# A change to a kernel

A Trainium2 kernel in Tile for eight cores. Each change is traced through the code before it is run; then its result is given, and at the end why.

## The inputs

From the reference program:

~~~python
kernel_name = 'mk_prb_d1_jaxref_r8_2d1c0c'
~~~

The reference program's inputs, by name, type and shape, before any split over the cores:

~~~text
L0_attn_x: bfloat16 [32, 256, 128]
L0_attn_wq: bfloat16 [16, 128, 8]
L0_attn_bq: bfloat16 [16, 1, 8]
L0_attn_wk: bfloat16 [16, 128, 8]
L0_attn_bk: bfloat16 [16, 1, 8]
L0_attn_wv: bfloat16 [16, 128, 8]
L0_attn_bv: bfloat16 [16, 1, 8]
L0_attn_wo: bfloat16 [128, 128]
L0_attn_bo: bfloat16 [128]
L0_ffn_W_r: bfloat16 [128, 128]
L0_ffn_W_k: bfloat16 [128, 128]
L0_ffn_W_v: bfloat16 [128, 128]
L0_ffn_mu_r: bfloat16 [128]
L0_ffn_mu_k: bfloat16 [128]
~~~

## The kernel

This version passes the check below.

~~~python
import numpy as np
import concourse.bass as bass
from concourse import mybir
from concourse.libnrt import (
    PhysicalAddress,
    get_dma_mask_from_physical,
    logical_to_physical_core_id,
)
F32 = mybir.dt.float32
BF16 = mybir.dt.bfloat16
ACT = mybir.ActivationFunctionType
ALU = mybir.AluOpType
ENG = mybir.EngineType
B, S, C, H, E = 4, 256, 128, 16, 8
EPS = 1e-5
SCALE = 1.0 / float(np.sqrt(E))
UNIT = 3
SAFE = 80.0 * float(np.sqrt(E))
AVN = 80
AVW = H * (E + 1) + AVN - (E + 1)
def input_shard_spec():
    return {"L0_attn_x": (("core_a", "core_b", "hbm"), None, None)}
def kernel(tc, ins, outs):
    nc = tc.nc
    out = outs[0]
    V, G, A, T, SY = nc.vector, nc.gpsimd, nc.scalar, nc.tensor, nc.sync
    const = tc.alloc_tile_pool(name="const", bufs=1)
    work = tc.alloc_tile_pool(name="work", bufs=1)
    slow = tc.alloc_tile_pool(name="slow", bufs=1)
    ppool = tc.alloc_tile_pool(name="ppool", bufs=6)
    ps_s = tc.alloc_tile_pool(name="ps_s", bufs=1, space=bass.MemoryType.PSUM)
    ps_av = tc.alloc_tile_pool(name="ps_av", bufs=1, space=bass.MemoryType.PSUM)
    ps_m = tc.alloc_tile_pool(name="ps_m", bufs=1, space=bass.MemoryType.PSUM)
    def ct(shape, dt, name):
        return const.tile(shape, dt, name=name)
    x_sb = [ct([128, 2, C], BF16, f"x{b}") for b in range(B)]
    xv = ins["L0_attn_x"].rearrange("b (p j) c -> b p j c", j=2)
    w, raw, mu = {}, {}, {}
    xqv = ins["L0_attn_x"].rearrange("b (j p o) c -> b o p j c", o=2, j=2)
    def load_x(eng, b):
        if b < B - 1:
            eng.dma_start(out=x_sb[b][:], in_=xv[b])
        else:
            for o in range(2):
                eng.dma_start(out=x_sb[b][64 * o:64 * o + 64, :, :], in_=xqv[b, o])
    def load_w(eng, n):
        w[n] = ct([128, H, E], BF16, n)
        eng.dma_start(out=w[n][:], in_=ins["L0_attn_" + n].rearrange("h d e -> d h e"))
    bkq = ct([128, 2], BF16, "bkq")
    def load_bias(eng, n):
        c = "kq".index(n[1])
        eng.dma_start(out=bkq[:, c:c + 1], in_=ins["L0_attn_" + n].rearrange("h o e -> (h e) o"))
    bvB = ct([128, H * E], BF16, "bvB")
    def load_raw(eng, n, k):
        raw[n] = ct([128, 128], BF16, "raw_" + n)
        eng.dma_start(out=raw[n][:], in_=ins[k][:, :])
    def load_mu(eng, n):
        mu[n] = ct([128, 1], BF16, "mu" + n)
        eng.dma_start(out=mu[n][:], in_=ins["L0_ffn_mu_" + n].rearrange("(c o) -> c o", o=1))
    pat = np.zeros((128, 4), np.float32)
    for p in range(128):
        pat[p, (p % 32) // 8] = 1.0
    mask = ct([128, 4], F32, "mask")
    mh = nc.inline_tensor(pat)
    boB = ct([128, 128], BF16, "boB")
    load_x(SY, 0)
    load_w(A, "wk")
    load_w(SY, "wq")
    SY.dma_start(out=mask[:], in_=mh[:, :])
    load_bias(SY, "bq")
    load_bias(SY, "bk")
    load_x(SY, 1)
    load_w(SY, "wv")
    SY.dma_start(out=bvB[:], in_=ins["L0_attn_bv"].rearrange("h o e -> o (h e)").broadcast_to([128, H * E]))
    load_raw(SY, "wo", "L0_attn_wo")
    load_raw(SY, "wr", "L0_ffn_W_r")
    load_raw(SY, "wkf", "L0_ffn_W_k")
    load_raw(SY, "wvf", "L0_ffn_W_v")
    load_mu(SY, "r")
    load_mu(SY, "k")
    SY.dma_start(out=boB[:], in_=ins["L0_attn_bo"].rearrange("(o c) -> o c", o=1).broadcast_to([128, 128]))
    load_x(SY, 2)
    load_x(SY, 3)
    ident = ct([128, 128], BF16, "ident")
    G.memset(ident[:], 0.0)
    G.affine_select(out=ident[:], in_=ident[:], compare_op=ALU.not_equal, fill=1.0,
                    base=0, pattern=[[-1, 128]], channel_multiplier=1)
    zeros = ct([128, 256], BF16, "zeros")
    V.memset(zeros[:], 0.0)
    mhalf = ct([128, 2], F32, "mhalf")
    V.memset(mhalf[:], -0.5)
    warm = ct([1, 2], F32, "warm")
    ones = ct([1, 2], F32, "ones")
    V.memset(ones[:], 1.0)
    eps = ct([128, 1], F32, "eps")
    V.memset(eps[:], EPS)
    blk = ct([128, H], BF16, "blk")
    G.memset(blk[:], 1.0)
    G.affine_select(out=blk[:], in_=blk[:], compare_op=ALU.is_ge, fill=0.0,
                    base=0, pattern=[[-E, H]], channel_multiplier=1)
    G.affine_select(out=blk[:], in_=blk[:], compare_op=ALU.is_ge, fill=0.0,
                    base=E - 1, pattern=[[E, H]], channel_multiplier=-1)
    one = ct([128, 1], BF16, "one")
    V.memset(one[:], 1.0)
    e_col = ct([128, 1], F32, "e_col")
    V.memset(e_col[:], float(np.exp(SCALE)))
    xnT = [ct([128, 2, 130], BF16, f"xnT{b}") for b in range(B)]
    vflat = [ct([128, H * (E + 1) + AVW], BF16, f"vaug{b}") for b in range(B)]
    vaug = [t[:, 0:2 * H * (E + 1)].rearrange("p (t h e) -> p t h e", t=2, e=E + 1) for t in vflat]
    for b in range(B):
        V.memset(xnT[b][:, 1, 0:2], 0.0)
        V.memset(vaug[b][:, :, :, E:E + 1], 1.0)
        V.memset(vflat[b][:, 2 * H * (E + 1):], 0.0)
    def cur(b, j):
        return xnT[b][:, j, 2:130]
    xpT = ct([128, 2, 128], BF16, "xpT")
    G.memset(xpT[:, 0, 0:1], 0.0)
    def last_prev():
        x = both(B - 1)
        G.tensor_copy(out=xpT[:, :, 64:128], in_=x[:, :, 0:64])
        G.tensor_copy(out=xpT[:, :, 1:64], in_=x[:, :, 64:127])
        G.tensor_copy(out=xpT[:, 1, 0:1], in_=x[:, 0, 127:128])
    def prev(b, j):
        if b == B - 1:
            return xpT[:, j, :]
        return xnT[b][:, 0, 2:130] if j else xnT[b][:, 1, 1:129]
    def both(b):
        return xnT[b][:, :, 2:130]
    def misc(shape, dt=F32):
        return ps_m.tile(shape, dt, name="misc", tag="misc")
    bkm = ct([128, 1], F32, "bkm")
    xns, mvs, rstds, sts = {}, {}, {}, {}
    def ln_stats(b, j):
        if b not in sts:
            sts[b] = work.tile([128, 2, 6], F32, name=f"st{b}")
        V.bn_stats(out=sts[b][:, j, :], in_=x_sb[b][:, j, :])
    def ln_rstd(b):
        mvs[b] = work.tile([128, 2, 2], F32, name=f"mv{b}")
        rstds[b] = work.tile([128, 2], F32, name=f"rstd{b}")
        if b == 0:
            std = [work.tile([128, 1], F32, name=f"std{j}") for j in range(2)]
            for j in range(2):
                V.bn_aggr(out=mvs[b][:, j, :], in_=sts[b][:, j, :])
                A.activation(std[j][:], mvs[b][:, j, 1:2], ACT.Sqrt, bias=eps[:])
            A.activation(warm[:], ones[:], ACT.Exp)
            for j in range(2):
                V.reciprocal(out=rstds[b][:, j:j + 1], in_=std[j][:])
            return
        for j in range(2):
            V.bn_aggr(out=mvs[b][:, j, :], in_=sts[b][:, j, :])
        ve = work.tile([128, 2], F32, name=f"ve{b}")
        V.tensor_scalar(out=ve[:], in0=mvs[b][:, :, 1], scalar1=EPS, scalar2=None, op0=ALU.add)
        G.tensor_tensor(out=rstds[b][:], in0=ve[:], in1=mhalf[:], op=ALU.pow)
    def ln_xn(b):
        xns[b] = work.tile([128, 2, C], BF16, name=f"xn{b}")
        for j in range(2):
            V.tensor_scalar(out=xns[b][:, j, :], in0=x_sb[b][:, j, :], scalar1=mvs[b][:, j, 0:1],
                            scalar2=rstds[b][:, j:j + 1], op0=ALU.subtract, op1=ALU.mult)
    def ln(b):
        for j in range(2):
            ln_stats(b, j)
        ln_rstd(b)
    def half16(ps, n):
        return ps[:, 256 * n:256 * n + 256].bitcast(BF16).rearrange("p (a c) -> p a c", a=4)
    def xT(b, extra=(), names=(), o=None):
        bank = misc([128, 512])
        xp = half16(bank, 0)
        for j in range(2):
            T.transpose(xp[:, j, :], xns[b][:, j, :], ident[:])
        for n, (ab, j) in enumerate(extra):
            T.transpose(xp[:, 2 + n, :], atts[ab][:, j, :, :].rearrange("p h e -> p (h e)"), ident[:])
        weights_mm(xp[:, 2:4, :], names)
        po = bank[:, 256:512].rearrange("p (j d) -> p j d", j=2)
        if o is not None:
            o_mm(po, o)
        V.tensor_copy(out=both(b), in_=xp[:, 0:2, :])
        if b == B - 1:
            last_prev()
        if extra:
            keep_attT(xp[:, 2:2 + len(extra), :], extra)
        weights_out(xp[:, 2:4, :], names)
        if o is not None:
            o_out(po, o)
    def keep_attT(ps, which):
        t = work.tile([128, len(which), 128], BF16, name="attT{}{}".format(*which[0]))
        V.tensor_copy(out=t[:], in_=ps)
        kept.append(t)
        for n, key in enumerate(which):
            attTs[key] = t[:, n, :]
    kqs, qT, kT, qm = {}, {}, {}, {}
    def flat(n):
        return w[n][:].rearrange("c h e -> c (h e)")
    def qk(b):
        ps = misc([128, 2, 256])
        pk, pq = ps[:, 0, :], ps[:, 1, :]
        kqs[b] = work.tile([128, 2, 256], BF16, name=f"kq{b}")
        kT[b], qT[b] = kqs[b][:, 0, :], kqs[b][:, 1, :]
        qm[b] = work.tile([128, 4, 256], BF16, name=f"qm{b}")
        if b == 0:
            pqs = [ps_banks("pq", 2)[:, 0, 0:128], ps_av.tile([128, 128], F32, name="pq1", tag="av")[:]]
            pk_all = ps_banks("pk", 1)[:, 0, 0:256]
            for j in range(2):
                at = slice(128 * j, 128 * j + 128)
                T.matmul(pk[:, at], wkm[:].rearrange("c h e -> c (h e)"), cur(b, j), start=True, stop=True)
                T.matmul(pqs[j], flat("wq"), cur(b, j), start=True, stop=True)
            A.activation(km0[:], pk, ACT.Identity, bias=bkm[:])
            for j in range(2):
                V.tensor_scalar(out=qT[b][:, 128 * j:128 * j + 128], in0=pqs[j], scalar1=bkq[:, 1:2], scalar2=None, op0=ALU.add)
            T.matmul(pk_all, flat("wk"), both(b), start=True, stop=True)
            V.tensor_scalar(out=kT[b], in0=pk_all, scalar1=bkq[:, 0:1], scalar2=None, op0=ALU.add)
        else:
            T.matmul(pk, flat("wk"), both(b), start=True, stop=True)
            T.matmul(pq, flat("wq"), both(b), start=True, stop=True)
            V.tensor_tensor(out=kqs[b][:], in0=ps[:], in1=bkq[:].rearrange("p (n o) -> p n o", o=1).broadcast_to([128, 2, 256]),
                            op=ALU.add)
    mask_b = ct([128, 4, 256], BF16, "mask_b")
    wkm, km0 = ct([128, H, E], BF16, "wkm"), ct([128, 256], BF16, "km0")
    G.memset(wkm[:], 0.0)
    G.tensor_copy(out=wkm[:].rearrange("c (g i) e -> c g i e", i=4)[:, :, 0, :],
                  in_=w["wk"][:].rearrange("c (g i) e -> c g i e", i=4)[:, :, 0, :])
    def masked(b, variants=(1, 2, 3)):
        if b:
            V.tensor_tensor(out=qm[b][:], in0=mask_b[:], in1=qT[b].rearrange("p (o s) -> p o s", o=1).broadcast_to([128, 4, 256]),
                            op=ALU.mult)
        else:
            for i in variants:
                V.tensor_scalar(out=qm[b][:, i, :], in0=qT[b], scalar1=mask[:, i:i + 1], scalar2=None, op0=ALU.mult)
    def fill(n):
        ps = misc([128, 256])
        for _ in range(n):
            T.matmul(ps[:], zeros[:, 0:128], zeros[:], start=True, stop=True)
    sq, attTs, kept, avs, pts, pend = {}, {}, [], {}, {}, []
    def squares(b):
        sq[b] = work.tile([128, 2, 256], BF16, name=f"sq{b}")
        G.tensor_tensor(out=sq[b][:], in0=kqs[b][:], in1=kqs[b][:], op=ALU.mult)
    HH = H // 2
    def shifted_attention():
        k_all, q_all = (nc.dram_tensor(n, [B, 128, 256], BF16) for n in ("k_all", "q_all"))
        v_all = nc.dram_tensor("v_all", [B, 2, 2, 128, HH * (E + 1)], BF16)
        for b in range(B):
            G.dma_start(out=q_all[b, :, :], in_=qT[b])
            G.dma_start(out=k_all[b, :, :], in_=kT[b])
            att = slow.tile([128, 2, H, E], BF16, name="satt")
            for c in range(2):
                qs = slow.tile([128, 2, 64], BF16, name="qs")
                for j in range(2):
                    G.dma_start(out=qs[:, j, :], in_=q_all[b, 64 * c:64 * c + 64, 128 * j:128 * j + 128].rearrange("c s -> s c"))
                G.dma_start(out=v_all[b, c, :, :, :].rearrange("t p f -> p t f"),
                            in_=vaug[b][:, :, HH * c:HH * c + HH, :].rearrange("p t h e -> p t (h e)"))
                kb = slow.tile([128, HH, E, 256], BF16, name="skb", tag="all")
                G.dma_start(out=kb[:].rearrange("p h e t -> p (h e t)"),
                            in_=k_all[b, 64 * c:64 * c + 64, :].rearrange("(o r) t -> o (r t)", o=1).broadcast_to([128, 64 * 256]))
                sc = slow.tile([128, 2, HH, 256], F32, name="ssc")
                for j in range(2):
                    q4 = qs[:, j, :].rearrange("p (h o e) -> p h o e", h=HH, o=1)
                    for t in range(2):
                        pr = slow.tile([128, HH, 128, E], F32, name="spr", tag="prod")
                        G.tensor_tensor(out=pr[:], in0=kb[:, :, :, 128 * t:128 * t + 128].rearrange("p h e t -> p h t e"),
                                        in1=q4.broadcast_to([128, HH, 128, E]), op=ALU.mult)
                        V.tensor_reduce(out=sc[:, j, :, 128 * t:128 * t + 128], in_=pr[:], op=ALU.add,
                                        axis=mybir.AxisListType.X)
                vb = slow.tile([128, 256, HH, E + 1], BF16, name="svb", tag="all")
                G.dma_start(out=vb[:].rearrange("p t h e -> p (t h e)"),
                            in_=v_all[b, c, :, :, :].rearrange("(o t) p f -> o (t p f)", o=1).broadcast_to([128, 256 * HH * (E + 1)]))
                for j in range(2):
                    top = slow.tile([128, HH, 1], F32, name="stop")
                    V.tensor_reduce(out=top[:, :, 0], in_=sc[:, j, :, :], op=ALU.max, axis=mybir.AxisListType.X)
                    V.tensor_tensor(out=sc[:, j, :, :], in0=sc[:, j, :, :], in1=top[:].broadcast_to([128, HH, 256]), op=ALU.subtract)
                    p = slow.tile([128, HH, 1, 256], BF16, name="sp")
                    G.tensor_tensor(out=p[:, :, 0, :], in0=e_col[:].rearrange("p (o u) -> p o u", o=1).broadcast_to([128, HH, 256]),
                                    in1=sc[:, j, :, :], op=ALU.pow)
                    pv = slow.tile([128, HH, E + 1, 256], BF16, name="spv", tag="prod")
                    G.tensor_tensor(out=pv[:], in0=p[:].broadcast_to([128, HH, E + 1, 256]),
                                    in1=vb[:].rearrange("p t h e -> p h e t"), op=ALU.mult)
                    av = slow.tile([128, HH, E + 1], F32, name="sav")
                    V.tensor_reduce(out=av[:], in_=pv[:], op=ALU.add, axis=mybir.AxisListType.X)
                    rden = slow.tile([128, HH, 1], F32, name="srden")
                    V.reciprocal(out=rden[:], in_=av[:, :, E:E + 1])
                    V.tensor_tensor(out=att[:, j, HH * c:HH * c + HH, :], in0=av[:, :, 0:E],
                                    in1=rden[:].broadcast_to([128, HH, E]), op=ALU.mult)
            to = base[b] if b in base else xbs[b]
            for c in range(2):
                wb = slow.tile([128, 64, 128], BF16, name="swb", tag="all")
                G.dma_start(out=wb[:].rearrange("p d c -> p (d c)"), in_=ins["L0_attn_wo"][64 * c:64 * c + 64, :].rearrange(
                    "(o d) c -> o (d c)", o=1).broadcast_to([128, 64 * 128]))
                for j in range(2):
                    pr = slow.tile([128, 64, 128], F32, name="swr", tag="prod")
                    G.tensor_tensor(out=pr[:], in0=wb[:], in1=att[:, j, :, :].rearrange("p (o h) e -> p o (h e)", o=1).broadcast_to(
                        [128, 64, 128]), op=ALU.mult)
                    po = slow.tile([128, 64], F32, name="spo")
                    V.tensor_reduce(out=po[:], in_=pr[:], op=ALU.add, axis=mybir.AxisListType.X)
                    V.tensor_tensor(out=to[:, j, 64 * c:64 * c + 64], in0=po[:], in1=to[:, j, 64 * c:64 * c + 64], op=ALU.add)
    def fall_back(k, sp):
        shifted_attention()
        for t in kept:
            V.memset(t[:], 0.0)
        left = {b for b in range(B) if (b, 0) not in attTs}
        for b in left:
            V.memset(qm[b][:], 0.0)
            V.memset(vaug[b][:, :, :, 0:E], 0.0)
            V.memset(atts[b][:], 0.0)
            if b in avs:
                V.memset(avs[b][:], 0.0)
                for st in range(2):
                    V.memset(avs[b][:, st, 0:H * (E + 1)].rearrange("p (h e) -> p h e", e=E + 1)[:, :, E:E + 1], 1.0)
        V.memset(sp[:], 0.0)
        for u in {id(t): t for n, bk, t in pend + [(0, 0, pts[u]) for u in range(k - 1, k + 2)]}.values():
            V.memset(u[:], 1.0)
    th = {}
    def v_mm(ps, b):
        for j in range(2):
            T.matmul(ps[:, j, :], both(b)[:, j, :], flat("wv"), start=True, stop=True)
    def v_out(ps, b):
        V.tensor_tensor(out=vaug[b][:, :, :, 0:E], in0=ps.rearrange("p j (h e) -> p j h e", e=E),
                        in1=bvB[:].rearrange("p (o h e) -> p o h e", o=1, e=E).broadcast_to([128, 2, H, E]), op=ALU.add)
    def r_mm(ps, b):
        for j in range(2):
            T.matmul(ps[:, j, :], cur(b, j), wT["wr", 0][:], start=True, stop=False)
            T.matmul(ps[:, j, :], prev(b, j), wT["wr", 1][:], start=False, stop=True)
    def gates(bs):
        ps = misc([128, 2, 2, 128])
        for n, b in enumerate(bs):
            r_mm(ps[:, n, :, :], b)
        t = work.tile([128, 2, 2, 128], BF16, name=f"th{bs[0]}")
        A.activation(t[:], ps[:], ACT.Tanh, scale=0.5)
        for n, b in enumerate(bs):
            th[b] = t[:, n, :, :]
    def k_mm(ps, b):
        for j in range(2):
            T.matmul(ps[:, j, :], wT["wkf", 0][:], cur(b, j), start=True, stop=False)
            T.matmul(ps[:, j, :], wT["wkf", 1][:], prev(b, j), start=False, stop=True)
    def k_out(ps, b):
        kr = work.tile([128, 2, 128], BF16, name=f"kr{b}")
        V.tensor_scalar(out=kr[:], in0=ps, scalar1=0.0, scalar2=None, op0=ALU.max)
        kas[b] = work.tile([128, 2, 128], BF16, name=f"ka{b}")
        G.tensor_tensor(out=kas[b][:], in0=kr[:], in1=kr[:], op=ALU.mult)
    def o_mm(ps, b):
        for j in range(2):
            T.matmul(ps[:, j, :], kas[b][:, j, :], wT["wvf"][:], start=True, stop=True)
    def o_out(ps, b):
        t1s[b] = work.tile([128, 2, 128], F32, name=f"t1{b}")
        V.scalar_tensor_tensor(out=t1s[b][:], in0=th[b], scalar=1.0, in1=ps, op0=ALU.add, op1=ALU.mult)
        if b < B - 1:
            add_base(b, G if b < B - 2 else V)
    def add_base(b, eng):
        base[b] = work.tile([128, 2, 128], F32, name=f"base{b}")
        eng.tensor_tensor(out=base[b][:], in0=t1s[b][:], in1=xbs[b][:], op=ALU.add)
    def n_mm(ps, _):
        for b in range(B):
            for c in range(4):
                T.matmul(ps.rearrange("p a (c h) -> p (a c) h", h=H)[:, 4 * b + c, :],
                         sq[b][:].rearrange("e n s -> e (n s)")[:, 128 * c:128 * c + 128], blk[:], start=True, stop=True)
    def n_out(ps, _):
        top = work.tile([128, 1], F32, name="top")
        V.tensor_reduce(out=top[:], in_=ps.rearrange("p a c -> p (a c)"), op=ALU.max, axis=mybir.AxisListType.X)
        guard["safe"] = work.tile([128, 1], BF16, name="safe")
        V.tensor_scalar(out=guard["safe"][:], in0=top[:], scalar1=SAFE, scalar2=None, op0=ALU.is_le)
    def p_mm(ps, b):
        for j in range(2):
            T.matmul(ps[:, j, :], attTs[b, j], wT["wo"][:], start=True, stop=True)
    def p_out(ps, b):
        V.tensor_tensor(out=obs[b][0][:], in0=ps, in1=base[b][:], op=ALU.add)
    kas, t1s, base, guard = {}, {}, {}, {}
    stage = {"v": (v_mm, v_out), "k": (k_mm, k_out), "o": (o_mm, o_out), "n": (n_mm, n_out), "p": (p_mm, p_out)}
    def chunk_mm(*what):
        ps = misc([128, 2, 2, 128])
        for n, (s, b) in enumerate(what):
            stage[s][0](ps[:, n, :, :], b)
        return [lambda s=s, b=b, n=n: stage[s][1](ps[:, n, :, :], b) for n, (s, b) in enumerate(what)]
    def chunk(*what):
        for f in chunk_mm(*what):
            f()
    wT = {}
    def weights_mm(ps, names):
        for c, n in enumerate(names):
            T.transpose(ps[:, c, :], raw[n][:], ident[:])
    def weights_out(ps, names):
        for c, n in enumerate(names):
            if n in ("wr", "wkf"):
                k = "r" if n == "wr" else "k"
                omu = ct([128, 1], F32, "omu" + k)
                V.tensor_scalar(out=omu[:], in0=mu[k][:], scalar1=-1.0, scalar2=1.0, op0=ALU.mult, op1=ALU.add)
                wT[n, 0] = ct([128, 128], BF16, n + "T0")
                wT[n, 1] = ct([128, 128], BF16, n + "T1")
                V.tensor_scalar(out=wT[n, 0][:], in0=ps[:, c, :], scalar1=mu[k][:], scalar2=None, op0=ALU.mult)
                V.tensor_scalar(out=wT[n, 1][:], in0=ps[:, c, :], scalar1=omu[:], scalar2=None, op0=ALU.mult)
            else:
                wT[n] = ct([128, 128], BF16, n + "T")
                V.tensor_scalar(out=wT[n][:], in0=ps[:, c, :], scalar1=0.5 if n == "wvf" else 1.0,
                                scalar2=None, op0=ALU.mult)
    def weights(*names):
        ps = misc([128, len(names), 128], BF16)
        weights_mm(ps, names)
        weights_out(ps, names)
    xbs = {}
    def xb(b):
        xbs[b] = work.tile([128, 2, 128], F32, name=f"xb{b}")
        for j in range(2):
            G.tensor_tensor(out=xbs[b][:, j, :], in0=x_sb[b][:, j, :], in1=boB[:], op=ALU.add)
    obs = [[ct([128, 2, 128], BF16, f"ob{b}")] for b in range(B - 1)]
    obs.append([ct([128, 1, 128], BF16, f"ob{B - 1}_{j}") for j in range(2)])
    atts = {}
    for b in range(B):
        atts[b] = ct([128, 2, H, E], BF16, f"att{b}")
    def place(b, h):
        g, i = h // 4, h % 4
        return i * 4 + g if b < B - 1 else i // 2 * 8 + g * 2 + i % 2
    def norm(b):
        av = avs[b][:, :, 0:H * (E + 1)].rearrange("p j (h e) -> p j h e", e=E + 1)
        rden = work.tile([128, 2, H, 1], F32, name=f"rden{b}")
        V.reciprocal(out=rden[:], in_=av[:, :, :, E:E + 1])
        for j in range(2):
            dst = atts[b][:, j, :, :].rearrange("p (g i) e -> p i g e", i=4)
            src, by = (t.rearrange("p (i g) e -> p i g e", i=4) for t in
                       (av[:, j, :, 0:E], rden[:, j, :, :].broadcast_to([128, H, E])))
            V.tensor_tensor(out=dst, in0=src, in1=by, op=ALU.mult)
    def norm_last(j, halves_, n, between=lambda: None):
        at, m = halves[j][halves_[0]], len(halves_)
        src = at[:, 0:2 * n * m * (E + 1)].rearrange("p (a h e) -> p a h e", a=m, e=E + 1)
        rden = work.tile([128, m, 2 * n, 1], F32, name=f"rden_last{j}{halves_[0]}")
        V.reciprocal(out=rden[:], in_=src[:, :, :, E:E + 1])
        between()
        dst = atts[B - 1][:, j, :, :].rearrange("p (g a c) e -> p a g c e", a=2, c=2)
        for k, a in enumerate(halves_):
            V.tensor_tensor(out=dst[:, a, 0:n, :, :], in0=src[:, k, :, 0:E].rearrange("p (g c) e -> p g c e", c=2),
                            in1=rden[:, k, :, :].broadcast_to([128, 2 * n, E]).rearrange("p (g c) e -> p g c e", c=2), op=ALU.mult)
    def attT(which, more=None, bank=None):
        bank = misc([128, 512]) if bank is None else bank
        ps = half16(bank, 0)
        ps2 = bank[:, 256:512].rearrange("p (j d) -> p j d", j=2)
        for n, (b, j) in enumerate(which):
            T.transpose(ps[:, n, :], atts[b][:, j, :, :].rearrange("p h e -> p (h e)"), ident[:])
        if more:
            stage[more[0]][0](ps2, more[1])
            stage[more[0]][1](ps2, more[1])
        keep_attT(ps[:, 0:len(which), :], which)
        return bank
    def flag(bank):
        T.matmul(bank[0:1, 128:129], guard["safe"][:], one[:], start=True, stop=True)
        guard["unsafe"] = work.tile([1, 1], mybir.dt.int32, name="flag")
        V.tensor_scalar(out=guard["unsafe"][:], in0=bank[0:1, 128:129], scalar1=127.5, scalar2=None, op0=ALU.is_lt)
    def oproj(which, ps=None):
        ps = misc([128, len(which), 2, 128]) if ps is None else ps
        for n, (b, js) in enumerate(which):
            for j in js:
                T.matmul(ps[:, n, j, :], attTs[b, j], wT["wo"][:], start=True, stop=True)
        for n, (b, js) in enumerate(which):
            dst = obs[b][0] if b < B - 1 else obs[b][js[0]]
            a, z = js[0], js[-1] + 1
            V.tensor_tensor(out=dst[:], in0=ps[:, n, a:z, :], in1=base[b][:, a:z, :], op=ALU.add)
    J = (0, 1)
    banks = [(b, (4 * g + i,), (0, 1)) for b in range(B - 1) for i in range(4) for g in range(4)]
    banks += [(B - 1, (4 * g + i, 4 * g + i + 1), (st,)) for st in range(2) for i in (0, 2) for g in range(4)]
    units = [banks[k:k + UNIT] for k in range(0, len(banks), UNIT)]
    K = len(units)
    free = UNIT * ((K - 1) % 2)
    def parts(bank):
        b, hs, sts = bank
        n = 128 * len(sts)
        return [(h, tt, (2 * c + tt) * n, n) for c, h in enumerate(hs) for tt in range(2)]
    def ps_banks(name, first, n=1):
        return ps_s.tile([128, n, 512], F32, name=name, offset=2048 * first)
    def scores(k):
        u = units[k]
        sp = ps_banks("sp", UNIT * ((k + 1) % 2), len(u))
        work_list = [[(n, bk) + p for p in parts(bk)] for n, bk in enumerate(u)]
        for r in range(max(len(x) for x in work_list)):
            for lst in work_list:
                if r < len(lst):
                    n, (b, hs, sts), h, tt, off, cols = lst[r]
                    g, i = h // 4, h % 4
                    on_k = b == 0 and i == 0
                    T.matmul(sp[:, n, off:off + cols], (km0 if on_k else kT[b])[32 * g:32 * g + 32, tt * 128:(tt + 1) * 128],
                             qT[b][32 * g:32 * g + 32, 0:256] if on_k else
                             qm[b][32 * g:32 * g + 32, i, sts[0] * 128:sts[0] * 128 + cols],
                             start=True, stop=True, tile_position=(32 * g, 0))
        return sp
    def exps(u, sp):
        pt = ppool.tile([128, UNIT, 512], BF16, name="pt", tag="pt")
        n = len(u)
        A.activation(pt[:, 0:n, :], sp[:, 0:n, :], ACT.Exp, scale=SCALE)
        return pt
    halves = {}
    def av_bank(n, bank, pt, width):
        b, hs, sts = bank
        if b not in avs:
            avs[b] = ps_av.tile([128, 2, AVW], F32, name="av", tag="av")
            if b == B - 1:
                halves[0] = [avs[b][:, 0, 0:AVW], avs[b][:, 0, 8 * (E + 1):AVW]]
        for h, tt, off, cols in parts(bank):
            if tt:
                continue
            for c, st in enumerate(sts):
                at, vat = place(b, h) * (E + 1), h * (E + 1)
                dst = avs[b][:, st, at:at + width]
                if b == B - 1:
                    at = place(b, h) % 8 * (E + 1)
                    dst = halves[st][place(b, h) // 8][:, at:at + width]
                for t in range(2):
                    o = off + t * cols + c * 128
                    T.matmul(dst, pt[:, n, o:o + 128], vflat[b][:, vat + t * H * (E + 1):vat + t * H * (E + 1) + width],
                             start=(t == 0), stop=(t == 1))
    J = (0, 1)
    def warm_av(n):
        ps = ps_av.tile([128, 256], F32, name="warm_av", tag="av")
        for _ in range(n):
            T.matmul(ps[:], zeros[:, 0:128], zeros[:], start=True, stop=True)
    late = {0: lambda: warm_av(4), 12: lambda: gates((2, 3))}
    plan = {
        0: lambda: chunk(("v", 0)),
        1: lambda: weights("wvf", "wo"),
        2: lambda: xT(1, names=("wkf",)),
        3: lambda: qk(1),
        4: lambda: chunk(("v", 1), ("k", 0)),
        5: lambda: weights("wr"),
        6: lambda: xT(2),
        7: lambda: qk(2),
        8: lambda: gates((0, 1)),
        9: lambda: chunk(("v", 2), ("k", 1)),
        10: lambda: xT(3, [(0, 0), (0, 1)], o=0),
        11: lambda: qk(3),
    }
    def full_mask():
        G.tensor_copy(out=mask_b[:], in_=mask[:].rearrange("p (i o) -> p i o", o=1).broadcast_to([128, 4, 256]))
    after = {
        0: [lambda: ln_xn(1), full_mask],
        1: [lambda: squares(0)],
        3: [lambda: masked(1), lambda: xb(0)],
        2: [lambda: ln(2)],
        4: [lambda: ln_xn(2)],
        6: [lambda: squares(1)],
        8: [lambda: masked(2), lambda: ln(3), lambda: squares(2)],
        9: [lambda: ln_xn(3), lambda: xb(1)],
        11: [lambda: masked(3), lambda: squares(3), lambda: xb(2)],
        13: [lambda: chunk(("v", 3), ("k", 2)), lambda: xb(3)],
    }
    def values(limit_batch, width):
        done = []
        while pend and pend[0][1][0] <= limit_batch:
            n, bank, pt = pend.pop(0)
            av_bank(n, bank, pt, width)
            done.append(bank)
        return done
    with tc.manual_schedule(engines={ENG.PE, ENG.Activation, ENG.DVE, ENG.Pool}):
        sp = ps_banks("warm_sp", 0)
        def keep_warm(n):
            for c in range(n):
                T.matmul(sp[:, 0, 0:256], zeros[:, 0:128], zeros[:], start=True, stop=True)
        FLAG = 15
        ahead, ahead_chunk = {8, 10, 11, 13}, {}
        keep_warm(15)
        ln(0)
        ln_xn(0)
        for j in range(2):
            tp = ps_av.tile([128, 128], BF16, name="tp", tag="av") if j else misc([128, 128], BF16)
            T.transpose(tp[:], xns[0][:, j, :], ident[:])
            V.tensor_copy(out=cur(0, j), in_=tp[:])
        keep_warm(1)
        V.tensor_tensor(out=bkm[:], in0=bkq[:, 0:1], in1=mask[:, 0:1], op=ALU.mult)
        qk(0)
        keep_warm(3)
        masked(0, (1,))
        ln(1)
        masked(0, (2, 3))
        sps = {}
        def compute(k):
            if k not in sps:
                sps[k] = scores(k)
        def av_of(u, width):
            pend.extend((n, bk, pts[u]) for n, bk in enumerate(units[u]))
            first = pend[0][1][0]
            done = values(first, width)
            return first if done[-1] == banks[16 * first + 15] else None
        for k in range(FLAG - 1):
            compute(k)
            if k in ahead_chunk:
                compute(k + 1)
            if k in plan:
                plan[k]()
            if k not in pts:
                pts[k] = exps(units[k], sps[k])
            if k in ahead:
                compute(k + 1)
            if k in late:
                late[k]()
            if k >= 2:
                b = av_of(k - 2, AVN if k < 15 else 48)
                if b is not None:
                    norm(b)
            for f in after.get(k, []):
                f()
        k = FLAG - 1
        compute(k)
        compute(k + 1)
        bank = attT([(1, 0), (1, 1)], more=("n", None))
        pts[k] = exps(units[k], sps[k])
        av_of(k - 2, 48)
        k = FLAG
        compute(k + 1)
        flag(bank)
        av_of(k - 2, 48)
        pts[k] = exps(units[k], sps[k])
        pts[k + 1] = exps(units[k + 1], sps[k + 1])
        rest = chunk_mm(("k", 3), ("o", 1))
        compute(k + 2)
        av_of(k - 1, 48)
        unsafe = nc.values_load(guard["unsafe"][0:1, 0:1], engines=[ENG.DVE, ENG.Pool])
        with tc.If(unsafe != 0, preferred_fallthrough_block=False):
            fall_back(k, sps[k + 2])
        pts[k + 2] = exps(units[k + 2], sps[k + 2])
        for f in rest:
            f()
        av_of(k, 48)
        norm(2)
        compute(k + 3)
        pts[k + 3] = exps(units[k + 3], sps[k + 3])
        chunk(("p", 0), ("o", 2))
        def last_values(u, st, width=48):
            for n, bk in enumerate(units[u]):
                if bk[2] == (st,):
                    av_bank(n, bk, pts[u], width)
        last_values(K - 6, 0)
        compute(K - 3)
        pts[K - 3] = exps(units[K - 3], sps[K - 3])
        chunk(("p", 1), ("o", 3))
        last_values(K - 5, 0)
        compute(K - 2)
        pts[K - 2] = exps(units[K - 2], sps[K - 2])
        last_values(K - 4, 0)
        norm_last(0, (0, 1), 4, lambda: attT([(2, 0), (2, 1)]))
        add_base(B - 1, V)
        compute(K - 1)
        pts[K - 1] = exps(units[K - 1], sps[K - 1])
        oproj([(2, J)])
        halves[1] = [ps_banks(f"av_last{a}", UNIT * (K % 2) + 1 + a)[:, 0, :] for a in range(2)]
        last_values(K - 4, 1)
        last_values(K - 3, 1)
        attT([(B - 1, 0)], bank=ps_av.tile([128, 512], F32, name="at", tag="av"))
        norm_last(1, (0,), 4)
        last_values(K - 2, 1, E + 1)
        oproj([(B - 1, (0,))], ps_banks("po_half", free)[:, :, 0:256].rearrange("p n (j d) -> p n j d", j=2))
        last_values(K - 1, 1, E + 1)
        norm_last(1, (1,), 4)
        attT([(B - 1, 1)])
        oproj([(B - 1, (1,))], ps_banks("po_last", free + 1)[:, :, 0:256].rearrange("p n (j d) -> p n j d", j=2))
    P64 = 64
    every = [ct([128, 8, 256], BF16, f"every{n}") for n in range(B - 1)]
    every += [ct([P64, 8, 256], BF16, f"every{n}") for n in (B - 1, B)]
    ov = out.rearrange("(r b) (p j) d -> b p r (j d)", b=B, j=2)
    pieces = [(ov[b], obs[b][0][:].rearrange("p j d -> p (j d)"), [(slice(0, 128), slice(0, 256))]) for b in range(B - 1)]
    pieces += [(ov[B - 1][P64 * n:P64 * n + P64], obs[B - 1][n][:, 0, :],
                [(slice(P64 * j, P64 * j + P64), slice(128 * j, 128 * j + 128)) for j in range(2)]) for n in range(2)]
    for dst, src, parts_ in pieces[B - 1:]:
        A.dma_start(out=dst[:, 0, :].rearrange("p (j d) -> j p d", j=2), in_=src)
    with tc.collective(replica_groups=[list(range(8))], shared_outs=[e[:] for e in every], sems=len(pieces)) as cc:
        for arm in tc.SwitchCoreId([ENG.Pool, ENG.SP]):
            rank = arm.logical % 8
            first = arm.logical - rank
            def phys(r):
                return logical_to_physical_core_id(first + r, arm.node_id_4, trn_type="TRN2")
            if rank == 0:
                cc.wait_entry_barrier(synchronizes=[e[:] for e in every])
                total = sum(bin(get_dma_mask_from_physical(phys(r), phys(0))).count("1") for r in range(1, 8))
                for n, (dst, src, parts_) in enumerate(pieces):
                    if n < B - 1:
                        SY.dma_start(out=dst[:, 0, :], in_=src)
                    cc.wait_inc(cc.sems[n], total * len(parts_), acquire=[every[n][:]])
                    SY.dma_start(out=dst[:, 1:8, :], in_=every[n][:, 1:8, :])
            else:
                pa = PhysicalAddress.from_phys(phys(0), node_id=arm.node_id_4)
                for n, (dst, src, parts_) in enumerate(pieces):
                    for rows, cols in parts_:
                        cc.remote_dma(every[n][:, rank, cols], src[rows, :],
                                      remote_sem=cc.sems[n], pid=pa.pnc, routing_id=pa.rid,
                                      dma_engine_mask=get_dma_mask_from_physical(phys(rank), phys(0)))
    for p in (ps_m, ps_av, ps_s, ppool, slow, work, const):
        p.release()
~~~

## The check

Each version is built for the chip and then run in the instruction-level simulator with its race detector on. The run must end, and the outputs must be finite and agree with the reference within bounds. A version can fail by a data race, a semaphore race, a deadlock, NaN or inf, wrong values, a read of memory that it has not written, or a refusal by the build. The simulator fills memory that was never written with NaN and refuses most reads of bytes that still belong to an earlier tile. Tile gives a tile its slot at its first write; tiles of one tag take their slots in the order in which the code first writes them, while other ready work may be reordered; a deadlock over slots is found when the kernel is built.

## Change 1, to the kernel above

~~~diff
--- before.py
+++ after.py
@@ -303,6 +303,7 @@
                 V.memset(avs[b][:], 0.0)
                 for st in range(2):
                     V.memset(avs[b][:, st, 0:H * (E + 1)].rearrange("p (h e) -> p h e", e=E + 1)[:, :, E:E + 1], 1.0)
+        V.memset(tails[:], 0.0)
         V.memset(sp[:], 0.0)
         for u in {id(t): t for n, bk, t in pend + [(0, 0, pts[u]) for u in range(k - 1, k + 2)]}.values():
             V.memset(u[:], 1.0)
@@ -448,6 +449,40 @@
             dst = obs[b][0] if b < B - 1 else obs[b][js[0]]
             a, z = js[0], js[-1] + 1
             V.tensor_tensor(out=dst[:], in0=ps[:, n, a:z, :], in1=base[b][:, a:z, :], op=ALU.add)
+    tails, one4 = ct([128, 2, 2, 32], BF16, "tails"), ct([128, 4], BF16, "one4")
+    G.memset(tails[:], 0.0)
+    G.memset(one4[:], 1.0)
+    def tail_values():
+        for c in range(2):
+            G.tensor_copy(out=tails[:, :, c, 16 + E * c:16 + E * c + E], in_=vaug[B - 1][:, :, H - 2 + c, 0:E])
+    def last_half(pt):
+        den = ps_banks("den", free)[:, 0, 0:4]
+        num = ps_banks("num", free + 2)[96:128, 0, 0:128]
+        po = ps_banks("po_last", free + 1)[:, 0, 0:128]
+        def p(c, t):
+            return pt[:, 0, (2 * c + t) * 128:(2 * c + t) * 128 + 128]
+        for c, cols in enumerate((slice(0, 3), slice(3, 4))):
+            for t in range(2):
+                T.matmul(den[:, cols], p(c, t), one4[:, cols], start=(t == 0), stop=(t == 1))
+        for c in range(2):
+            for t in range(2):
+                T.matmul(num, tails[:, t, c, :], p(c, t), start=(c + t == 0), stop=(c + t == 2), tile_position=(0, 96))
+        r4 = work.tile([128, 4, 1], BF16, name="r4")
+        with nc.allow_low_precision("a factor of bf16 values"):
+            V.reciprocal(out=r4[:, :, 0], in_=den)
+        n = (H - 2) * E
+        ps = misc([128, 128], BF16)
+        T.transpose(ps[0:n, :], atts[B - 1][:, 1, 0:H - 2, :].rearrange("p h e -> p (h e)"), ident[:])
+        rows = ps_av.tile([128, 128], F32, name="rows", tag="av")[96:128, :]
+        T.matmul(rows, r4[:].broadcast_to([128, 4, E]), ident[:], start=True, stop=True, tile_position=(0, 96))
+        nT, attb = work.tile([128, 128], F32, name="nT"), work.tile([128, 128], BF16, name="attb")
+        V.tensor_copy(out=nT[96:128, :], in_=num)
+        t = work.tile([128, 128], BF16, name="attT_last")
+        V.tensor_copy(out=t[0:n, :], in_=ps[0:n, :])
+        T.matmul(po, t[0:n, :], wT["wo"][0:n, :], start=True, stop=False)
+        V.tensor_tensor(out=attb[96:128, :], in0=rows, in1=nT[96:128, :], op=ALU.mult)
+        T.matmul(po, attb[96:128, :], wT["wo"][96:128, :], start=False, stop=True, tile_position=(96, 0))
+        V.tensor_tensor(out=obs[B - 1][1][:, 0, :], in0=po, in1=base[B - 1][:, 1, :], op=ALU.add)
     J = (0, 1)
     banks = [(b, (4 * g + i,), (0, 1)) for b in range(B - 1) for i in range(4) for g in range(4)]
     banks += [(B - 1, (4 * g + i, 4 * g + i + 1), (st,)) for st in range(2) for i in (0, 2) for g in range(4)]
@@ -532,7 +567,7 @@
         8: [lambda: masked(2), lambda: ln(3), lambda: squares(2)],
         9: [lambda: ln_xn(3), lambda: xb(1)],
         11: [lambda: masked(3), lambda: squares(3), lambda: xb(2)],
-        13: [lambda: chunk(("v", 3), ("k", 2)), lambda: xb(3)],
+        13: [lambda: chunk(("v", 3), ("k", 2)), tail_values, lambda: xb(3)],
     }
     def values(limit_batch, width):
         done = []
@@ -638,11 +673,8 @@
         attT([(B - 1, 0)], bank=ps_av.tile([128, 512], F32, name="at", tag="av"))
         norm_last(1, (0,), 4)
         last_values(K - 2, 1, E + 1)
-        oproj([(B - 1, (0,))], ps_banks("po_half", free)[:, :, 0:256].rearrange("p n (j d) -> p n j d", j=2))
-        last_values(K - 1, 1, E + 1)
-        norm_last(1, (1,), 4)
-        attT([(B - 1, 1)])
-        oproj([(B - 1, (1,))], ps_banks("po_last", free + 1)[:, :, 0:256].rearrange("p n (j d) -> p n j d", j=2))
+        norm_last(1, (1,), 3, lambda: oproj([(B - 1, (0,))], ps_av.tile([128, 1, 2, 128], F32, name="po_half", tag="av")))
+        last_half(pts[K - 1])
     P64 = 64
     every = [ct([128, 8, 256], BF16, f"every{n}") for n in range(B - 1)]
     every += [ct([P64, 8, 256], BF16, f"every{n}") for n in (B - 1, B)]
~~~

### Trace

1. The hunks in order.
   - Fall-back arm: adds `V.memset(tails[:], 0.0)`.
   - New const tiles `tails` [128,2,2,32] and `one4` [128,4], bf16, filled by Pool, and `tail_values`, which copies from `vaug[3]`.
   - `last_half`: PSUM tiles `den` (bank `free`), `num` (bank `free + 2`, partitions 96-127), `po_last` (bank `free + 1`), a `misc` bank, and `rows` under tag `av`. Work tiles `r4`, `nT`, `attb`, `attT_last`.
   - `after[13]` gains `tail_values`.
   - Tail of the schedule: `po_half` moves to tag `av`. `norm_last(1, (1,), ...)` covers n=3. The last unit's value matmuls, `attT([(B - 1, 1)])` and its `oproj` go, replaced by `last_half(pts[K - 1])`.

2. Unit numbers. `banks` has 48 + 16 = 64 entries and UNIT is 3, so K=22 and unit 21 holds only bank 63, which is `(3, (14, 15), (1,))`. Unit 20 holds 60, 61, 62: heads (2,3), (6,7), (10,11), st 1. Does `norm_last(1, (1,), 3)` read columns nobody wrote? `place % 8` for these heads gives 0 to 5, each written nine columns wide, so 0..53 are written. The read is `at[:, 0:54]`. It closes exactly.

3. Destination of that norm: `dst[:, 1, 0:3]` with h = 4g+2a+c is heads 2,3,6,7,10,11. Heads 0,1,4,5,8,9,12,13 come from `norm_last(1, (0,), 4)`. So `atts[3][:, 1, 0:14, :]` is complete when it is transposed.

4. PSUM offsets. `free` = 3*((22-1)%2) = 3, so den is bank 3, po 4, num 5. `scores(21)` uses first = 3*(22%2) = 0, one bank. `scores(20)` used 3..5, and its last reader is `exps(units[K - 2], ...)`, issued well before. `av_last0/1` sit in banks 1 and 2. No live tile shares a bank with the new ones.

5. Tag `av`, one slot. First-write order is `avs[3]`, then `at`, `po_half`, `rows`. `halves[0]` was last read in `norm_last(0, ...)`; `at` is last read by `keep_attT`; `po_half` is written and read inside the `between` call; `rows` comes after. Could a later value matmul still write `avs[3]`? `last_values(.., 1)` goes to `halves[1]` in `ps_s`. No cycle over the slot arises. `misc` was last used by `oproj([(2, J)])`, already read out.

6. `den`: `p(c, t)` takes columns (2c+t)*128, which matches `parts` with n=128. Columns 0:3 get head 14's sum, column 3 gets head 15's. The second group's `start` clears the bank's bits, but the first group has already finished. The Trainium skill's page on PSUM says that only bits are cleared, not data, so the sums stay.

7. `num`: lhsT `tails[:, t, c, :]` is 128 by 32 and the moving operand is 128 by 128, giving 32 partitions at 96, consistent with `tile_position=(0, 96)`. Flags: (0,0) starts, (0,1) and (1,0) continue, (1,1) stops. Rows 0..15 are zero, 16..23 head 14, 24..31 head 15. The other head's columns are zero in each `c` slice, from `G.memset(tails[:], 0.0)`.

8. `tail_values` reads `vaug[3][:, :, 14 + c, 0:8]`, shape [128,2,8], written by `v_out` in the chunk just before it in `after[13]`. The loop reaches k=13 because `range(FLAG - 1)` is 0..13. Vector writes and Pool reads through tracked tiles, so the semaphore is generated. All operands are in SBUF, legal for Pool.

9. `rows`: `r4` broadcast gives columns 0..23 head 14's reciprocal and 24..31 head 15's. Against `ident` this yields [32,128] at partitions 96..127, and rows 16..23 and 24..31 line up with `num`. Is a stationary operand with an inner step of 0 in three dims accepted? The partition dim is normal, and the operand encoding allows element steps per dim. The Trainium skill does not say that a zero step is refused there; the builder's lines are not printed, so some doubt stays.

10. `V.tensor_tensor(out=attb[96:128, :], in0=rows, in1=nT[96:128, :])`: one PSUM input, one SBUF input, fp32 times fp32 into bf16 SBUF. `nT` was copied from `num` just before. The reciprocal to bf16 is inside `allow_low_precision`; its rounding is about that of the bf16 values around it.

11. Output projection. First matmul: K=112, heads 0..13 with wo rows 0..111. Second: K=32, rows 96..127. Are rows 96..111 counted twice? `attb` there is reciprocal times 0, finite since `den` is a sum of exponentials, hence 0. Rows 112..127 add heads 14 and 15. The sum is right.

12. Those two matmuls accumulate in bank 4 from a full-height tile and a (96,0) row tile. Do they collide? PSUM tracking gives two TensorE instructions queue order only, which is stated not to cover different row tiles. The skill's measured collision is for row tiles of one tiling mode; here the first tile includes row group 3, which the second needs, and matmuls start and end in program order. The second also waits for the `attb` product, issued on Vector behind the copy of `t` that starts the first. That puts a Vector instruction's length between them but is no completion wait. The printed lines do not settle whether the check reports it.

13. Unwritten bytes: `ps` rows 0..111 are written and copied; `t` beyond 112 is not read. `attb` and `nT` are read only at 96..127. `po` and `base[3][:, 1, :]` are both [128,128], and `base[3]` comes from `add_base(B - 1, V)`.

14. Fall-back arm: `tails` zeroed gives `num` 0. `qm[3]` zeroed gives p = 1 and den = 256, so the tail contributes nothing and `base` carries the answer. The name `tails` is bound before `fall_back` is called. Space: about 1.4 KiB is added to a total near 192 KiB of about 208.

15. Removed code: the old `oproj` wrote `obs[3][1]`, which the last add of `last_half` now writes in full, before the outgoing DMA and the collective.

16. Weighing: values, slots and first writes close. The riskiest access is the second `po` matmul from row tile (96,0), closed mostly by program order with an overlapping row group and the wait on `attb`; next is the zero-step stationary operand. The forecast is that the version passes, with a bank conflict as the leading alternative.

Verdict before the run: it passes the check (chance of passing: 69 in 100).

### Result

The version was refused by the build.

~~~text
AssertionError: matmul: the stationary operand (lhsT) lowers to [[4, 128], [1, 4], [0, 8]], which must be a [K, M] pattern with exactly one free dimension (got 3 dims including the partition dim); slice or rearrange lhsT so its free dims merge (the compiler back end: "RHS AP can only have one free dimension")
~~~

## Trying a fix

The message refuses a stationary operand that lowers to [[4, 128], [1, 4], [0, 8]]. In `last_half`, `r4` is [128, 4, 1], so its partition step is 4. `r4[:].broadcast_to([128, 4, E])` adds a step of 0 with count E = 8. Steps 1 over 4 and 0 over 8 cannot merge, so the `rows` matmul has two free dims where one is allowed. Step 9 doubted this operand, but asked about the zero step. This repair supplies 32 stored columns, 24 for head 14 and 8 for head 15. Widening `one4` lets the `den` matmuls produce them, so `r4` becomes a plain [128, 32] tile with no extra instruction. The other stationary operands of `last_half` have one free dim or merge into one: `p(c, t)`, `tails[:, t, c, :]`, `t`, `attb` and the `(h e)` view of `atts`.

~~~diff
--- before.py
+++ after.py
@@ -450,5 +450,5 @@
             a, z = js[0], js[-1] + 1
             V.tensor_tensor(out=dst[:], in0=ps[:, n, a:z, :], in1=base[b][:, a:z, :], op=ALU.add)
-    tails, one4 = ct([128, 2, 2, 32], BF16, "tails"), ct([128, 4], BF16, "one4")
+    tails, one4 = ct([128, 2, 2, 32], BF16, "tails"), ct([128, 4 * E], BF16, "one4")
     G.memset(tails[:], 0.0)
     G.memset(one4[:], 1.0)
@@ -457,10 +457,10 @@
             G.tensor_copy(out=tails[:, :, c, 16 + E * c:16 + E * c + E], in_=vaug[B - 1][:, :, H - 2 + c, 0:E])
     def last_half(pt):
-        den = ps_banks("den", free)[:, 0, 0:4]
+        den = ps_banks("den", free)[:, 0, 0:4 * E]
         num = ps_banks("num", free + 2)[96:128, 0, 0:128]
         po = ps_banks("po_last", free + 1)[:, 0, 0:128]
         def p(c, t):
             return pt[:, 0, (2 * c + t) * 128:(2 * c + t) * 128 + 128]
-        for c, cols in enumerate((slice(0, 3), slice(3, 4))):
+        for c, cols in enumerate((slice(0, 3 * E), slice(3 * E, 4 * E))):
             for t in range(2):
                 T.matmul(den[:, cols], p(c, t), one4[:, cols], start=(t == 0), stop=(t == 1))
@@ -468,12 +468,12 @@
             for t in range(2):
                 T.matmul(num, tails[:, t, c, :], p(c, t), start=(c + t == 0), stop=(c + t == 2), tile_position=(0, 96))
-        r4 = work.tile([128, 4, 1], BF16, name="r4")
+        r4 = work.tile([128, 4 * E], BF16, name="r4")
         with nc.allow_low_precision("a factor of bf16 values"):
-            V.reciprocal(out=r4[:, :, 0], in_=den)
+            V.reciprocal(out=r4[:], in_=den)
         n = (H - 2) * E
         ps = misc([128, 128], BF16)
         T.transpose(ps[0:n, :], atts[B - 1][:, 1, 0:H - 2, :].rearrange("p h e -> p (h e)"), ident[:])
         rows = ps_av.tile([128, 128], F32, name="rows", tag="av")[96:128, :]
-        T.matmul(rows, r4[:].broadcast_to([128, 4, E]), ident[:], start=True, stop=True, tile_position=(0, 96))
+        T.matmul(rows, r4[:], ident[:], start=True, stop=True, tile_position=(0, 96))
         nT, attb = work.tile([128, 128], F32, name="nT"), work.tile([128, 128], BF16, name="attb")
         V.tensor_copy(out=nT[96:128, :], in_=num)
~~~

`r4[:]` lowers to one free dim of 32, and its columns 0 to 23 and 24 to 31 keep the heads that `tails` expects. Both `den` groups stay in bank 3 and finish one after the other. The tiles grow by 56 bytes each per partition. The main risk is one that the refusal may have hidden: the two `po` matmuls accumulate in bank 4 from a full-height tile and from row tile (96, 0), and queue order may not satisfy the check. Chance of passing: 66 in 100.

The patched version passed the check.

The run confirms that the 32-column `r4` cures the fault, and the check also accepts the two `po` matmuls that the forecast feared; the patched version was not run on a chip. The patch adds no wait and gives up no part of the change: `last_half` stays whole, with wider `den` matmuls and reciprocal. No other printed operand needs the same mending. The run does not test the six edited lines one by one.

## Why change 1 failed

The rule comes from the builder's assertion: a stationary operand is [K, M] with exactly one free dim. Two free dims of count above 1 merge only if the outer step equals the inner step times the inner count. Before the change, the stationary operands were plain slices or views that merge, such as `flat("wq")`, so the build had nothing to refuse.

On a chip. The build refuses this version, so no program exists and nothing reaches a chip.

The trace in hindsight. Step 9 named the right operand, and its question even counted three dims, but its answer weighed only the zero step. It said "the operand encoding allows element steps per dim" and stopped in doubt. It carried a general operand layout over to the stationary operand and never wrote out the lowered pattern.

The printed code gave a hint: other stationary operands are flattened or sliced to one free dim, as in `wkm[:].rearrange("c h e -> c (h e)")` and `pt[:, n, o:o + 128]`. Step 16 then ranked this below the row-tile question.

Step 14's "about 1.4 KiB" is slightly high. The new tiles named in step 1 come to 1296 bytes per partition, about 1.3 KiB before padding.

Step 12 left open whether the check would report the two `po` matmuls. The patched version keeps that pair and passed, so the check does not report it; that says nothing of two row tiles in one bank on a chip.

To carry over. When a change passes a broadcast or multi-dim view as the stationary operand of a matmul, write out its step and count pairs and check that the free dims merge into one; a step-0 inner dim under a step-1 outer dim of count above 1 does not.
